# Rescheduling the early second layer norm and the last weight-transpose steps across all engines

A Trainium2 kernel in raw Bass, reviewed for correctness before it was run.

## The reference

~~~python
import numpy as np
import jax
import jax.numpy as jnp
def _softmax(x, axis=-1):
    return jax.nn.softmax(x, axis=axis)
def _gelu(x):
    return jax.nn.gelu(x, approximate=True)
def _silu(x):
    return jax.nn.silu(x)
def _sigmoid(x):
    return jax.nn.sigmoid(x)
def _layernorm(x, axis=-1, eps=1e-05):
    m = jnp.mean(x, axis=axis, keepdims=True)
    v = jnp.var(x, axis=axis, keepdims=True)
    return (x - m) / jnp.sqrt(v + eps)
def _scatter_add(tgt, idx, src, axis=0):
    return tgt.at[idx].add(src)
def _segment_sum(src, seg, n):
    return jax.ops.segment_sum(src, seg, n)
kernel_name = 'mk_xattn_ffn_d1_seqx_r4_6b01bd'
def setup_inputs(seed: int=0):
    np.random.seed(seed)
    _w = jnp.asarray
    def _rec_inputs():
        import jax
        import jax.numpy as jnp
        _rk = jax.random.key(seed)
        x = -0.0005207 + 1.001 * jax.random.normal(jax.random.fold_in(_rk, 1), (16, 128, 512), jnp.float32)
        _lenS = 128 - jax.random.randint(jax.random.fold_in(_rk, 7), (16,), 0, max(1, 128 // 4) + 1, jnp.int32)
        _lenS2 = 128 - jax.random.randint(jax.random.fold_in(_rk, 8), (16,), 0, max(1, 128 // 4) + 1, jnp.int32)
        _ctx_2048P = jax.random.normal(jax.random.fold_in(_rk, 11), (16, 16, 512), jnp.float32)
        _ctx_2048c = jax.random.dirichlet(jax.random.fold_in(_rk, 511), 0.3 * jnp.ones((16,), jnp.float32), (16, 128))
        _ctx_2048t = jnp.einsum('bsk,bkd->bsd', _ctx_2048c, _ctx_2048P)
        _ctx_2048t = _ctx_2048t * jax.lax.rsqrt(jnp.mean(jnp.square(_ctx_2048t)) + 1e-12) * 0.953939
        ctx_2048 = -0.000514642 + 1.00011 * (_ctx_2048t + 0.3 * jax.random.normal(jax.random.fold_in(_rk, 611), (16, 128, 512), jnp.float32))
        return (x, ctx_2048)
    x, ctx_2048 = _rec_inputs()
    def _L0_xattn_setup():
        import jax, jax.numpy as jnp
        import numpy as np
        from math import sqrt
        key = jax.random.key(seed)
        kq, kk, kv = jax.random.split(key, 3)
        B, D, N = (8, 128, 512)
        Q = jax.random.normal(kq, (B, D, N), dtype=jnp.float32)
        K = jax.random.normal(kk, (B, D, N), dtype=jnp.float32)
        V = jax.random.normal(kv, (B, D, N), dtype=jnp.float32)
        return {'Q': Q, 'K': K, 'V': V}
    _L0_xattn_all = _L0_xattn_setup()
    _L0_xattn_in = {k: v for k, v in _L0_xattn_all.items() if k in ()}
    del _L0_xattn_all
    def _L0_ffn_setup():
        import jax, jax.numpy as jnp
        import numpy as np
        GROUP_SIZE = 64
        def ternary_quant(w_fp32, g=GROUP_SIZE):
            w = w_fp32.astype(jnp.bfloat16)
            w_g = w.reshape(-1, g)
            scale = jnp.clip(jnp.mean(jnp.abs(w_g), axis=-1, keepdims=True), 1e-08, None)
            q = jnp.clip(jnp.round(w_g / scale), -1, 1)
            w_hat = (q * scale).reshape(w.shape)
            return w + jax.lax.stop_gradient(w_hat - w)
        def rms_norm(x):
            eps = jnp.finfo(x.dtype).eps.astype(jnp.float32)
            xf = x.astype(jnp.float32)
            inv = jax.lax.rsqrt(jnp.mean(xf * xf, axis=-1, keepdims=True) + eps)
            return (xf * inv).astype(x.dtype)
        key = jax.random.key(seed)
        k1, k2, k3 = jax.random.split(key, 3)
        B, S, D = (2, 512, 512)
        H = 4 * D
        x = jax.random.normal(k1, (B, S, D), dtype=jnp.float32).astype(jnp.bfloat16)
        w_gate_up = jax.random.normal(k2, (2 * H, D), dtype=jnp.float32) * 0.02
        w_proj = jax.random.normal(k3, (D, H), dtype=jnp.float32) * 0.02
        return {'x': x, 'w_gate_up': w_gate_up, 'w_proj': w_proj}
    _L0_ffn_all = _L0_ffn_setup()
    _L0_ffn_in = {k: v for k, v in _L0_ffn_all.items() if k in ('w_gate_up', 'w_proj')}
    del _L0_ffn_all
    return {'x': x, 'ctx_2048': ctx_2048, 'L0_ffn_w_gate_up': _L0_ffn_in['w_gate_up'], 'L0_ffn_w_proj': _L0_ffn_in['w_proj']}
def reference(x, ctx_2048, L0_ffn_w_gate_up, L0_ffn_w_proj):
    import jax
    import jax.numpy as jnp
    def _L0_xattn_ref(Q, K, V):
        import jax, jax.numpy as jnp
        import numpy as np
        from math import sqrt
        dk = Q.shape[1]
        x = jnp.einsum('bdn,bdm->bnm', Q, K) / sqrt(dk)
        score = jax.nn.sigmoid(x)
        out = jnp.einsum('bvn,bnm->bvm', V, score)
        return out
    def _L0_ffn_ref(x, w_gate_up, w_proj):
        import jax, jax.numpy as jnp
        import numpy as np
        GROUP_SIZE = 64
        def ternary_quant(w_fp32, g=GROUP_SIZE):
            w = w_fp32.astype(jnp.bfloat16)
            w_g = w.reshape(-1, g)
            scale = jnp.clip(jnp.mean(jnp.abs(w_g), axis=-1, keepdims=True), 1e-08, None)
            q = jnp.clip(jnp.round(w_g / scale), -1, 1)
            w_hat = (q * scale).reshape(w.shape)
            return w + jax.lax.stop_gradient(w_hat - w)
        def rms_norm(x):
            eps = jnp.finfo(x.dtype).eps.astype(jnp.float32)
            xf = x.astype(jnp.float32)
            inv = jax.lax.rsqrt(jnp.mean(xf * xf, axis=-1, keepdims=True) + eps)
            return (xf * inv).astype(x.dtype)
        wq_gu = ternary_quant(w_gate_up)
        gu = jnp.einsum('bsd,hd->bsh', x, wq_gu)
        gate, up = jnp.split(gu, 2, axis=-1)
        h = jax.nn.silu(gate) * up
        hn = rms_norm(h)
        wq_p = ternary_quant(w_proj)
        return jnp.einsum('bsh,dh->bsd', hn, wq_p)
    x = x + _L0_xattn_ref(_layernorm(x, axis=-1), ctx_2048, ctx_2048)
    x = x + _L0_ffn_ref(_layernorm(x, axis=-1), L0_ffn_w_gate_up, L0_ffn_w_proj)
    return x
_drawn_inputs = setup_inputs
def setup_inputs(seed=0):
    import zlib
    import numpy as np
    out = dict(_drawn_inputs(seed))
    spreads = {}
    factors = {}
    for name, (base, spread) in spreads.items():
        noise = np.random.default_rng([zlib.crc32(name.encode()), seed]).standard_normal(out[name].shape)
        drawn = base * np.exp(spread * noise) if base else spread * noise
        out[name] = jnp.asarray(drawn.astype(out[name].dtype))
    for name, factor in factors.items():
        out[name] = (out[name] * factor).astype(out[name].dtype)
    return out
~~~

## The kernel before

This version passed the check below.

~~~python
from contextlib import ExitStack
import concourse.bass as bass
from concourse import mybir
F32 = mybir.dt.float32
F32R = mybir.dt.float32r
F16 = mybir.dt.float16
BF16 = mybir.dt.bfloat16
U32 = mybir.dt.uint32
ALU = mybir.AluOpType
ACT = mybir.ActivationFunctionType
AX = mybir.AxisListType
P = 128
GROUP = 64
WAKE = (7, 3)
X_SCALE = 2048.0
BF16_1E8 = 1.0011717677116394e-08
LN_EPS = 1e-5
RMS_EPS = 2.0 ** -23
def wait(engine, semaphore, value):
    if isinstance(value, int) and value <= 0:
        return
    engine.wait_ge(semaphore, value)
def alone(engine, semaphore, value, made, count):
    engine.wait_ge(made, count)
    wait(engine, semaphore, value)
def row(tensor, i):
    if isinstance(i, int):
        return tensor[:, i, :]
    return tensor[:, bass.ds(i, 1), :].rearrange("p a n -> p (a n)")
def xattn_ffn(nc, x, ctx, w_gate_up, w_proj, out):
    B, S, D = x.shape
    H = w_proj.shape[1]
    KD = D // P
    HC = H // P
    TILES = B
    TPB = 4
    BLOCKS = TILES // TPB
    TOK = TPB * P
    W_COLS = 2 * D
    GPS = W_COLS // GROUP
    GU_STEPS = 2 * H // P // 2
    PER_J = 4
    NJ = HC // PER_J
    LAST = B - 1
    LN2_AT = B - TPB - 1
    LOOPED = LN2_AT // 2 * 2
    assert S == P and D == 512 and H == 4 * D and GU_STEPS == B
    with ExitStack() as stack:
        def sb(name, shape, dt, at=stack):
            return at.enter_context(nc.sbuf_tensor(name, shape, dt))
        def psum(name, shape, dt):
            return stack.enter_context(nc.psum_tensor(name, shape, dt))
        def sem(name):
            return stack.enter_context(nc.semaphore(name))
        X1 = sb("X1", [P, TILES, D], F32)
        WT = sb("WT", [P, 2 * H // P, D], BF16)
        x2T = sb("x2T", [P, 2 * TPB, 2 * D], F16)
        normed = [sb(f"normed{i}", [P, D], F32) for i in range(2)]
        x2_parts = sb("x2_parts", [P, 2, D], F16)
        w_in = [sb(f"w_in{i}", [P, W_COLS], BF16) for i in range(2)]
        w_abs = sb("w_abs", [P, W_COLS], BF16)
        w_q = [sb(f"w_q{i}", [P, W_COLS], BF16) for i in range(2)]
        scale_b = sb("scale_b", [P, W_COLS], BF16)
        half_b = sb("half_b", [P, W_COLS], BF16)
        w_sum = sb("w_sum", [P, GPS], F32)
        w_scale = sb("w_scale", [P, GPS], BF16)
        ident = sb("ident", [P, P], F32)
        ident16 = sb("ident16", [P, P], F16)
        identb = sb("identb", [P, P], BF16)
        ones = sb("ones", [P, 1], F32)
        sigmoid_table = sb("sigmoid_table", [P, 1], F32)
        silu_table = sb("silu_table", [P, 1], F32)
        neg_half = sb("neg_half", [P, TPB], F32)
        stats = sb("stats", [P, 6], F32)
        mean_var = [sb(f"mean_var{i}", [P, 2], F32) for i in range(2)]
        var_eps = [sb(f"var_eps{i}", [P, 1], F32) for i in range(2)]
        rstd = [sb(f"rstd{i}", [P, 1], F32) for i in range(2)]
        stats2 = sb("stats2", [P, 6], F32)
        mean_var2 = sb("mean_var2", [P, 2], F32)
        var_eps2 = sb("var_eps2", [P, 1], F32)
        rstd2 = sb("rstd2", [P, 1], F32)
        mean_sq = sb("mean_sq", [P, TPB], F32)
        inv_rms = sb("inv_rms", [P, TPB], F32)
        with ExitStack() as phase1:
            C = [sb(f"C{i}", [P, D], F32, phase1) for i in range(2)]
            scores = [sb(f"scores{i}", [P, KD, D], F32, phase1) for i in range(2)]
            VT = [sb(f"VT{i}", [P, D], F32, phase1) for i in range(2)]
            q_hi = [sb(f"q_hi{i}", [P, D], F32R, phase1) for i in range(2)]
            q_lo = [sb(f"q_lo{i}", [P, D], F32R, phase1) for i in range(2)]
            k_hi = [sb(f"k_hi{i}", [P, D], F32R, phase1) for i in range(2)]
            k_lo = [sb(f"k_lo{i}", [P, D], F32R, phase1) for i in range(2)]
            x2_early = sb("x2_early", [P, D], F32, phase1)
        with ExitStack() as phase2:
            h_hi = sb("h_hi", [P, HC, TOK], F32R, phase2)
            h_lo = sb("h_lo", [P, HC, TOK], F32R, phase2)
            WpT = sb("WpT", [P, HC, D], F32R, phase2)
            silu = [sb(f"silu{i}", [P, TOK], F32, phase2) for i in range(2)]
            h = [sb(f"h{i}", [P, TOK], F32, phase2) for i in range(2)]
            sq_acc = sb("sq_acc", [P, TOK], F32, phase2)
        pair = [psum(f"pair{i}", [P, 2, D], F32) for i in range(2)]
        acc = [psum(f"acc{i}", [P, D], F32) for i in range(2)]
        w_bank = psum("w_bank", [P, 2 * D], BF16)
        x_bank = psum("x_bank", [P, 2 * D], F16)
        attn_out, vt_bank = acc
        ss_bank = w_bank[:, 0:2 * TPB].bitcast(F32)
        x_in = [sem(f"x_in{i}") for i in range(2)]
        ctx_in = [sem(f"ctx_in{i}") for i in range(2)]
        wt_in = [sem(f"wt_in{i}") for i in range(2)]
        out_done = sem("out_done")
        ident_made, consts_made, idents_cast = sem("ident_made"), sem("consts_made"), sem("idents_cast")
        zeros_made = sem("zeros_made")
        s_stats, var_ready, rstd_ready, q_ready = sem("s_stats"), sem("var_ready"), sem("rstd_ready"), sem("q_ready")
        kh_ready, qh_ready, kl_ready, ql_ready = sem("kh_ready"), sem("qh_ready"), sem("kl_ready"), sem("ql_ready")
        vt_done, vt_ready = sem("vt_done"), sem("vt_ready")
        qk_done, sig_ready, av_done, res_ready = sem("qk_done"), sem("sig_ready"), sem("av_done"), sem("res_ready")
        wsum_ready, wscale_ready, wabs_ready, wb_ready, w_step, w_quant = (
            sem("wsum_ready"), sem("wscale_ready"), sem("wabs_ready"), sem("wb_ready"), sem("w_step"), sem("w_quant"))
        wt_done, wt_ready = sem("wt_done"), sem("wt_ready")
        s_stats2, var2_ready, rstd2_ready, x2_ready = sem("s_stats2"), sem("var2_ready"), sem("rstd2_ready"), sem("x2_ready")
        x2h_ready, x2l_ready, xt_done, xt_ready = sem("x2h_ready"), sem("x2l_ready"), sem("xt_done"), sem("xt_ready")
        gate_done, up_done, silu_ready, h_ready = sem("gate_done"), sem("up_done"), sem("silu_ready"), sem("h_ready")
        hh_ready, hl_ready, sq_ready, acc_ready = sem("hh_ready"), sem("hl_ready"), sem("sq_ready"), sem("acc_ready")
        ss_done, ms_ready, inv_ready = sem("ss_done"), sem("ms_ready"), sem("inv_ready")
        proj_done, out_ready = sem("proj_done"), sem("out_ready")
        ZEROED = 2
        FREE = 2
        def ln2_slot(b):
            return isinstance(b, int) and LN2_AT <= b < LN2_AT + TPB
        def batch(dram, b):
            if isinstance(b, int):
                return dram[b]
            return dram[bass.ds(b, 1)].rearrange("a s d -> (a s) d")
        wg_rows = w_gate_up.rearrange("(n t p) d -> n p t d", t=2, p=P)
        wp_rows = w_proj.rearrange("(j p) (f c) -> f j p c", p=P, c=W_COLS)
        WP_STEPS = wp_rows.shape[0] * wp_rows.shape[1]
        STEPS = GU_STEPS + WP_STEPS
        block = stack.enter_context(nc.Block())
        @block.sync
        def _(sp):
            def load(b, p):
                if not isinstance(b, int) or b >= 2:
                    sp.wait_ge(var_ready, b - 1)
                sp.dma_start(row(X1, b), batch(x, b)).then_inc(x_in[p], 16)
                if not isinstance(b, int) or b >= 2:
                    sp.wait_ge(kl_ready, b - 1)
                    sp.wait_ge(vt_done, b - 1)
                sp.dma_start(C[p][:, :], batch(ctx, b)).then_inc(ctx_in[p], 16)
            load(0, 0)
            load(1, 1)
            with sp.Fori(1, B // 2) as i:
                for p in range(2):
                    load(i * 2 + p, p)
            with sp.Fori(0, TILES) as t:
                sp.wait_ge(out_ready, t + 1)
                sp.dma_start(batch(out, t), row(X1, t)).then_inc(out_done, 16)
            sp.wait_ge(out_done, 16 * TILES)
        @block.gpsimd
        def _(pool):
            def load_w(n, p):
                wait(pool, w_quant, n - 1)
                src = wg_rows[n] if isinstance(n, int) else wg_rows[bass.ds(n, 1)].rearrange("a p t d -> (a p) t d")
                pool.dma_start(w_in[p][:, :].rearrange("p (t d) -> p t d", t=2), src).then_inc(wt_in[p], 16)
            def load_wp(j, f):
                wait(pool, w_quant, j * 2 + (GU_STEPS + f - 1))
                src = wp_rows[f, j] if isinstance(j, int) else wp_rows[f, bass.ds(j, 1)].rearrange("a p c -> (a p) c")
                pool.dma_start(w_in[f][:, :], src).then_inc(wt_in[f], 16)
            def rstd_of(b, p):
                pool.wait_ge(var_ready, b + 1)
                nc.gpsimd.tensor_tensor(rstd[p][:, :], var_eps[p][:, :], neg_half[:, 0:1], ALU.pow).then_inc(rstd_ready, 1)
            def k_low(b, p):
                pool.wait_ge(kh_ready, b + 1)
                nc.gpsimd.tensor_tensor(k_lo[p][:, :], C[p][:, :], k_hi[p][:, :].bitcast(F32),
                                        ALU.subtract).then_inc(kl_ready, 1)
            def low_parts(b, p):
                wait(pool, qk_done, 2 * (b - 1))
                k_low(b, p)
                pool.wait_ge(qh_ready, b + 1)
                nc.gpsimd.tensor_tensor(q_lo[p][:, :], normed[p][:, :], q_hi[p][:, :].bitcast(F32),
                                        ALU.subtract).then_inc(ql_ready, 1)
            def rstd2_of(t):
                pool.wait_ge(var2_ready, t + 1)
                nc.gpsimd.tensor_tensor(rstd2[:, :], var_eps2[:, :], neg_half[:, 0:1], ALU.pow).then_inc(rstd2_ready, 1)
            def x2_low(t, rows):
                pool.wait_ge(x2h_ready, t + 1)
                nc.gpsimd.tensor_tensor(x2_parts[:, 1, :], rows[:, :], x2_parts[:, 0, :],
                                        ALU.subtract).then_inc(x2l_ready, 1)
            load_w(0, 0)
            load_w(1, 1)
            nc.gpsimd.memset(ident[:, :], 0.0).then_inc(ident_made, 1)
            pool.wait_ge(ident_made, 1)
            nc.gpsimd.affine_select(out=ident[:, :], in_=ident[:, :], compare_op=ALU.not_equal, fill=1.0, base=0,
                                    pattern=[[-1, P]], channel_multiplier=1).then_inc(ident_made, 1)
            pool.wait_ge(consts_made, 2)
            rstd_of(0, 0)
            k_low(0, 0)
            rstd_of(1, 1)
            def slot(b, p):
                if not isinstance(b, int) or b + 1 <= LAST:
                    low_parts(b + 1, 1 - p)
                if ln2_slot(b - 1):
                    x2_low(b - 1 - LN2_AT, x2_early)
                if not isinstance(b, int) or b + 2 <= LAST:
                    rstd_of(b + 2, p)
                if ln2_slot(b):
                    rstd2_of(b - LN2_AT)
                if isinstance(b, int) and b == LAST:
                    load_wp(0, 0)
                elif not isinstance(b, int) or b >= 1:
                    load_w(b + 1, 1 - p)
            for b in range(4):
                slot(b, b % 2)
            with pool.Fori(2, LOOPED // 2) as i:
                slot(i * 2, 0)
                slot(i * 2 + 1, 1)
            for b in range(LOOPED, B):
                slot(b, b % 2)
            load_wp(0, 1)
            def ffn_block(b):
                first = isinstance(b, int) and b == 0
                last = isinstance(b, int) and b == BLOCKS - 1
                alone(pool, ss_done, b, consts_made, 2)
                nc.gpsimd.memset(sq_acc[:, :], 0.0).then_inc(acc_ready, ZEROED)
                def chunks(j, more=False):
                    for cc in range(PER_J):
                        g = b * HC + j * PER_J + cc
                        if more and cc in (1, 3):
                            load_wp(j + 1, cc // 2)
                        if first:
                            pool.wait_ge(hh_ready, g + 1)
                            nc.gpsimd.tensor_tensor(row(h_lo, j * PER_J + cc), h[cc % 2][:, :],
                                                    row(h_hi, j * PER_J + cc).bitcast(F32),
                                                    ALU.subtract).then_inc(hl_ready, 1)
                        pool.wait_ge(sq_ready, g + 1)
                        pool.wait_ge(acc_ready, g + (b + 1) * ZEROED)
                        nc.gpsimd.tensor_tensor(sq_acc[:, :], sq_acc[:, :], silu[cc % 2][:, :], ALU.add).then_inc(acc_ready, 1)
                        if cc == 0 and not first and not last:
                            rstd2_of((b + 1) * TPB + j)
                        if cc == 1 and not first and not last:
                            x2_low((b + 1) * TPB + j, normed[0])
                if first:
                    with pool.Fori(0, NJ - 1) as j:
                        chunks(j, True)
                    chunks(NJ - 1)
                    rstd2_of(TPB)
                    x2_low(TPB, normed[0])
                    rstd2_of(TPB + 1)
                else:
                    with pool.Fori(0, NJ) as j:
                        chunks(j)
                pool.wait_ge(ms_ready, b + 1)
                nc.gpsimd.tensor_tensor(inv_rms[:, :], mean_sq[:, :], neg_half[:, :], ALU.pow).then_inc(inv_ready, 1)
                if first:
                    for t in range(TPB + 1, 2 * TPB):
                        if t > TPB + 1:
                            rstd2_of(t)
                        x2_low(t, normed[0])
            ffn_block(0)
            with pool.Fori(1, BLOCKS - 1) as b:
                ffn_block(b)
            ffn_block(BLOCKS - 1)
        @block.scalar
        def _(act):
            def kq_high(b, p, landed):
                k_high(b, p, landed)
                q_high(b, p)
            def k_high(b, p, landed):
                wait(act, qk_done, 2 * (b - 1))
                act.wait_ge(ctx_in[p], landed)
                nc.scalar.activation(k_hi[p][:, :], C[p][:, :], ACT.Copy).then_inc(kh_ready, 1)
            def q_high(b, p):
                act.wait_ge(q_ready, b + 1)
                nc.scalar.activation(q_hi[p][:, :], normed[p][:, :], ACT.Copy).then_inc(qh_ready, 1)
            def vt_out(b, p):
                act.wait_ge(vt_done, b + 1)
                wait(act, av_done, b - 1)
                nc.scalar.activation(VT[p][:, :], vt_bank[:, :], ACT.Copy).then_inc(vt_ready, 1)
            def spread_scales(n):
                act.wait_ge(wscale_ready, n + 1)
                wait(act, w_step, n * 4 - 2)
                s = w_scale[:, :].unsqueeze(2).broadcast_to([P, GPS, GROUP])
                nc.scalar.activation(half_b[:, :].rearrange("p (g e) -> p g e", e=GROUP), s, ACT.Copy,
                                     scale=0.5).then_inc(wb_ready, 1)
                nc.scalar.activation(scale_b[:, :].rearrange("p (g e) -> p g e", e=GROUP), s,
                                     ACT.Copy).then_inc(wb_ready, 1)
            def wt_out(n):
                act.wait_ge(wt_done, n + 1)
                dst = WT[:, bass.ds(n * 2, 2), :] if not isinstance(n, int) else WT[:, 2 * n:2 * n + 2, :]
                nc.scalar.activation(dst.rearrange("p a n -> p (a n)"), w_bank[:, :], ACT.Copy).then_inc(wt_ready, 1)
            def x2_high(t, rows):
                act.wait_ge(x2_ready, t + 1)
                wait(act, xt_done, t)
                nc.scalar.activation(x2_parts[:, 0, :], rows[:, :], ACT.Copy).then_inc(x2h_ready, 1)
            def xt_out(t, at):
                act.wait_ge(xt_done, t + 1)
                nc.scalar.activation(row(x2T, at), x_bank[:, :], ACT.Copy).then_inc(xt_ready, 1)
            act.wait_ge(consts_made, 1)
            nc.scalar.activation(sigmoid_table[:, :], ones[:, :], ACT.Sigmoid)
            kq_high(0, 0, 16)
            k_high(1, 1, 16)
            vt_out(0, 0)
            q_high(1, 1)
            def slot(b, p, half):
                if not isinstance(b, int) or 2 <= b + 1 <= LAST:
                    kq_high(b + 1, 1 - p, 16 * (half + 1 + p))
                if ln2_slot(b - 1):
                    x2_high(b - 1 - LN2_AT, x2_early)
                if ln2_slot(b - 2):
                    xt_out(b - 2 - LN2_AT, b - 2 - LN2_AT)
                if not isinstance(b, int) or b >= 1:
                    vt_out(b, p)
                for i in range(2):
                    act.wait_ge(qk_done, b * 2 + i + 1)
                    nc.scalar.activation(scores[p][:, 2 * i:2 * i + 2, :], pair[i][:, :, :], ACT.Sigmoid,
                                         scale=float(S) ** -0.5).then_inc(sig_ready, 1)
                if not isinstance(b, int) or b >= 2:
                    wt_out(b - 2)
                spread_scales(b)
            for b in range(4):
                slot(b, b % 2, b // 2)
            with act.Fori(2, LOOPED // 2) as i:
                slot(i * 2, 0, i)
                slot(i * 2 + 1, 1, i)
            for b in range(LOOPED, B):
                slot(b, b % 2, b // 2)
            xt_out(TPB - 1, TPB - 1)
            wt_out(LAST - 1)
            def ffn_block(b, at_next):
                first = isinstance(b, int) and b == 0
                last = isinstance(b, int) and b == BLOCKS - 1
                def chunks(j):
                    for cc in range(PER_J):
                        g = b * HC + j * PER_J + cc
                        p = cc % 2
                        act.wait_ge(gate_done, g + 1)
                        act.wait_ge(acc_ready, g + (b * ZEROED + 1))
                        nc.scalar.activation(silu[p][:, :], pair[p][:, 0, :], ACT.Silu,
                                             scale=1.0 / X_SCALE).then_inc(silu_ready, 1)
                        if first and cc in (0, 2):
                            spread_scales(j * 2 + (GU_STEPS + cc // 2))
                            if cc == 2:
                                wp_out(j, 0)
                            elif isinstance(j, int):
                                wt_out(GU_STEPS - 1)
                            else:
                                wp_out(j - 1, 1)
                        act.wait_ge(h_ready, g + 1 + FREE)
                        if first:
                            nc.scalar.activation(row(h_hi, j * PER_J + cc), h[p][:, :], ACT.Copy).then_inc(hh_ready, 1)
                        nc.scalar.activation(silu[p][:, :], h[p][:, :], ACT.Square).then_inc(sq_ready, 1)
                        if cc == 1 and not first and not last:
                            x2_high((b + 1) * TPB + j, normed[0])
                        if cc == 3 and not first and not last:
                            xt_out((b + 1) * TPB + j, at_next * TPB + j)
                if first:
                    chunks(0)
                    with act.Fori(1, NJ) as j:
                        chunks(j)
                    wp_out(NJ - 1, 1)
                    for u in range(TPB):
                        x2_high(TPB + u, normed[0])
                        xt_out(TPB + u, at_next * TPB + u)
                else:
                    with act.Fori(0, NJ) as j:
                        chunks(j)
            def wp_out(j, f):
                act.wait_ge(wt_done, j * 2 + (GU_STEPS + f + 1))
                dst = WpT[:, 8 * f:8 * f + 8, bass.ds(j * P, P)]
                nc.scalar.activation(dst, w_bank[:, :].rearrange("p (c d) -> p c d", d=P), ACT.Copy).then_inc(wt_ready, 1)
            nc.scalar.activation(silu_table[:, :], ones[:, :], ACT.Silu)
            ffn_block(0, 1)
            with act.Fori(1, BLOCKS - 1) as b:
                ffn_block(b, b - 1)
            ffn_block(BLOCKS - 1, 0)
        @block.vector
        def _(dve):
            def ln1_stats(b, p, landed):
                dve.wait_ge(x_in[p], landed)
                nc.vector.bn_stats(stats[:, :], row(X1, b)).then_inc(s_stats, 1)
                dve.wait_ge(s_stats, b * 2 + 1)
            def ln1_variance(b, p):
                nc.vector.bn_aggr(mean_var[p][:, :], stats[:, :]).then_inc(s_stats, 1)
                dve.wait_ge(s_stats, b * 2 + 2)
                nc.vector.tensor_scalar(var_eps[p][:, :], mean_var[p][:, 1:2], LN_EPS, None,
                                        ALU.add).then_inc(var_ready, 1)
            def ln1_apply(b, p):
                dve.wait_ge(rstd_ready, b + 1)
                wait(dve, ql_ready, b - 1)
                nc.vector.tensor_scalar(normed[p][:, :], row(X1, b), mean_var[p][:, 0:1], rstd[p][:, :],
                                        ALU.subtract, ALU.mult).then_inc(q_ready, 1)
            def residual(b):
                dve.wait_ge(av_done, b + 1)
                nc.vector.tensor_tensor(row(X1, b), row(X1, b), attn_out[:, :], ALU.add).then_inc(res_ready, 1)
            def group_scales(n, p, landed):
                dve.wait_ge(wt_in[p], landed)
                nc.vector.tensor_reduce(w_sum[:, :], w_in[p][:, :].rearrange("p (g e) -> p g e", e=GROUP), AX.X, ALU.add,
                                        apply_absolute_value=True).then_inc(wsum_ready, 1)
            def round_scales(n):
                dve.wait_ge(wsum_ready, n + 1)
                wait(dve, wb_ready, n * 2)
                nc.vector.tensor_scalar(w_scale[:, :], w_sum[:, :], 1.0 / GROUP, BF16_1E8, ALU.mult,
                                        ALU.max).then_inc(wscale_ready, 1)
            def magnitudes(n, p):
                wait(dve, w_quant, n)
                nc.vector.tensor_scalar(w_abs[:, :].bitcast(U32), w_in[p][:, :].bitcast(U32), 0x7FFF7FFF, None,
                                        ALU.bitwise_and).then_inc(wabs_ready, 1)
            def q_mask(n, p):
                wait(dve, wt_done, n - 1)
                dve.wait_ge(wb_ready, n * 2 + 1)
                dve.wait_ge(wabs_ready, n + 1)
                nc.vector.tensor_tensor(w_q[p][:, :], w_abs[:, :], half_b[:, :], ALU.is_gt).then_inc(w_step, 1)
            def q_hat(n, p):
                dve.wait_ge(wb_ready, n * 2 + 2)
                dve.wait_ge(w_step, n * 4 + 1)
                nc.vector.tensor_tensor(w_q[p][:, :], w_q[p][:, :], scale_b[:, :], ALU.mult).then_inc(w_step, 1)
            def q_minus(n, p):
                dve.wait_ge(w_step, n * 4 + 2)
                nc.vector.tensor_tensor(w_q[p][:, :], w_q[p][:, :], w_abs[:, :], ALU.subtract).then_inc(w_step, 1)
            def q_plus(n, p):
                dve.wait_ge(w_step, n * 4 + 3)
                nc.vector.tensor_tensor(w_q[p][:, :], w_q[p][:, :], w_abs[:, :], ALU.add).then_inc(w_step, 1)
            def q_sign(n, p):
                dve.wait_ge(w_step, n * 4 + 4)
                nc.vector.scalar_tensor_tensor(w_q[p][:, :].bitcast(U32), w_in[p][:, :].bitcast(U32), 0x80008000,
                                               w_q[p][:, :].bitcast(U32), ALU.bitwise_and,
                                               ALU.bitwise_or).then_inc(w_quant, 1)
            def ln2_stats(t):
                wait(dve, rstd2_ready, t)
                nc.vector.bn_stats(stats2[:, :], row(X1, t)).then_inc(s_stats2, 1)
                dve.wait_ge(s_stats2, t * 2 + 1)
            def ln2_variance(t):
                nc.vector.bn_aggr(mean_var2[:, :], stats2[:, :]).then_inc(s_stats2, 1)
                dve.wait_ge(s_stats2, t * 2 + 2)
                nc.vector.tensor_scalar(var_eps2[:, :], mean_var2[:, 1:2], X_SCALE ** -2, LN_EPS * X_SCALE ** -2,
                                        ALU.mult, ALU.add).then_inc(var2_ready, 1)
            def ln2_apply(t, rows):
                dve.wait_ge(rstd2_ready, t + 1)
                wait(dve, x2l_ready, t)
                nc.vector.tensor_scalar(rows[:, :], row(X1, t), mean_var2[:, 0:1], rstd2[:, :],
                                        ALU.subtract, ALU.mult).then_inc(x2_ready, 1)
            def ln2(t, rows):
                ln2_stats(t)
                ln2_variance(t)
                ln2_apply(t, rows)
            nc.vector.memset(ones[:, :], 1.0).then_inc(consts_made, 1)
            nc.vector.memset(neg_half[:, :], -0.5).then_inc(consts_made, 1)
            nc.vector.memset(x2T[:, 0, :], 0.0).then_inc(zeros_made, 1)
            ln1_stats(0, 0, 16)
            ln1_variance(0, 0)
            dve.wait_ge(ident_made, 2)
            nc.vector.tensor_copy(ident16[:, :], ident[:, :]).then_inc(idents_cast, 1)
            nc.vector.tensor_copy(identb[:, :], ident[:, :]).then_inc(idents_cast, 1)
            ln1_apply(0, 0)
            ln1_stats(1, 1, 16)
            ln1_variance(1, 1)
            dve.wait_ge(qh_ready, 1)
            nc.vector.tensor_tensor(q_lo[0][:, :], normed[0][:, :], q_hi[0][:, :].bitcast(F32),
                                    ALU.subtract).then_inc(ql_ready, 1)
            ln1_apply(1, 1)
            def slot(b, p, half):
                if not isinstance(b, int) or 2 <= b + 1 <= LAST:
                    ln1_apply(b + 1, 1 - p)
                if not isinstance(b, int) or 2 <= b <= LN2_AT:
                    residual(b - 2)
                step = not isinstance(b, int) or b >= 1
                if step:
                    q_mask(b - 1, 1 - p)
                ahead = not isinstance(b, int) or b + 2 <= LAST
                if ahead:
                    ln1_stats(b + 2, p, 16 * (half + 2))
                if step:
                    q_hat(b - 1, 1 - p)
                if ahead:
                    ln1_variance(b + 2, p)
                if ln2_slot(b):
                    ln2_stats(b - LN2_AT)
                if step:
                    q_minus(b - 1, 1 - p)
                if ln2_slot(b):
                    ln2_variance(b - LN2_AT)
                group_scales(b, p, 16 * (half + 1))
                if step:
                    q_plus(b - 1, 1 - p)
                round_scales(b)
                if step:
                    q_sign(b - 1, 1 - p)
                if isinstance(b, int) and LN2_AT <= b <= LAST:
                    residual(b - 1)
                magnitudes(b, p)
                if ln2_slot(b):
                    ln2_apply(b - LN2_AT, x2_early)
            for b in range(4):
                slot(b, b % 2, b // 2)
            with dve.Fori(2, LOOPED // 2) as i:
                slot(i * 2, 0, i)
                slot(i * 2 + 1, 1, i)
            for b in range(LOOPED, B):
                slot(b, b % 2, b // 2)
            dve.sem_inc(h_ready, FREE)
            dve.sem_inc(hl_ready, FREE)
            n = GU_STEPS - 1
            q_mask(n, 1)
            q_hat(n, 1)
            q_minus(n, 1)
            group_scales(n + 1, 0, 16 * ((n + 1) // 2 + 1))
            q_plus(n, 1)
            round_scales(n + 1)
            q_sign(n, 1)
            magnitudes(n + 1, 0)
            residual(LAST)
            def ffn_block(b):
                first = isinstance(b, int) and b == 0
                last = isinstance(b, int) and b == BLOCKS - 1
                def chunks(j, end=False):
                    for cc in range(PER_J):
                        c = j * PER_J + cc
                        g = b * HC + j * PER_J + cc
                        p = cc % 2
                        n = j * 2 + (GU_STEPS + cc // 2)
                        more = not (end and cc >= 2)
                        f = cc // 2
                        if cc == 0 and not first and not last:
                            ln2_stats((b + 1) * TPB + j)
                        dve.wait_ge(silu_ready, g + 1)
                        dve.wait_ge(up_done, g + 1)
                        dve.wait_ge(hl_ready, g + 1)
                        nc.vector.tensor_tensor(h[p][:, :], silu[p][:, :], pair[p][:, 1, :], ALU.mult).then_inc(h_ready, 1)
                        if cc == 0 and not first and not last:
                            ln2_variance((b + 1) * TPB + j)
                        if not first:
                            dve.wait_ge(h_ready, g + 1 + FREE)
                            nc.vector.tensor_copy(row(h_hi, c), h[p][:, :]).then_inc(hh_ready, 1)
                            if cc == 1 and not last:
                                ln2_apply((b + 1) * TPB + j, normed[0])
                            dve.wait_ge(hh_ready, g + 1)
                            nc.vector.tensor_tensor(row(h_lo, c), h[p][:, :], row(h_hi, c).bitcast(F32),
                                                    ALU.subtract).then_inc(hl_ready, 1)
                        if first and p == 0:
                            q_mask(n, f)
                            q_hat(n, f)
                            q_minus(n, f)
                            if more:
                                group_scales(n + 1, 1 - f, j * 16 + 16 * ((GU_STEPS + 1 + cc // 2) // 2 + 1))
                            q_plus(n, f)
                            if more:
                                round_scales(n + 1)
                            if not more:
                                q_sign(n, f)
                        if first and p == 1 and more:
                            q_sign(n, f)
                            magnitudes(n + 1, 1 - f)
                if first:
                    with dve.Fori(0, NJ - 1) as j:
                        chunks(j)
                    chunks(NJ - 1, end=True)
                    ln2(TPB, normed[0])
                    ln2(TPB + 1, normed[0])
                else:
                    with dve.Fori(0, NJ) as j:
                        chunks(j)
                dve.wait_ge(ss_done, b + 1)
                nc.vector.tensor_scalar(mean_sq[:, :], ss_bank, 1.0 / H, RMS_EPS * X_SCALE ** 2,
                                        ALU.mult, ALU.add).then_inc(ms_ready, 1)
                dve.wait_ge(inv_ready, b + 1)
                for u in range(TPB):
                    t = b * TPB + u
                    dve.wait_ge(proj_done, t + 1)
                    nc.vector.scalar_tensor_tensor(row(X1, t), acc[u % 2][:, :], inv_rms[:, u:u + 1], row(X1, t),
                                                   ALU.mult, ALU.add).then_inc(out_ready, 1)
                    if first and u < TPB - 2:
                        ln2(TPB + u + 2, normed[0])
            ffn_block(0)
            with dve.Fori(1, BLOCKS - 1) as b:
                ffn_block(b)
            ffn_block(BLOCKS - 1)
        @block.tensor
        def _(pe):
            def transpose_ctx(b, p, landed):
                pe.wait_ge(ctx_in[p], landed)
                wait(pe, vt_ready, b)
                for n in range(KD):
                    last = nc.tensor.transpose(vt_bank[:, n * P:(n + 1) * P], C[p][:, n * P:(n + 1) * P], ident[:, :])
                last.then_inc(vt_done, 1)
            def qk_first():
                order = ((q_hi, qh_ready, k_hi, kh_ready), (q_hi, qh_ready, k_lo, kl_ready), (q_lo, ql_ready, k_hi, kh_ready))
                for a, (left, left_ready, right, right_ready) in enumerate(order):
                    pe.wait_ge(left_ready, 1)
                    pe.wait_ge(right_ready, 1)
                    for n in range(KD):
                        last = nc.tensor.matmul(pair[n // 2][:, n % 2, :], left[0][:, n * P:(n + 1) * P], right[0][:, :],
                                                start=(a == 0), stop=(a == 2))
                        if a == 2 and n % 2:
                            last.then_inc(qk_done, 1)
            def qk(b, p):
                pe.wait_ge(kl_ready, b + 1)
                pe.wait_ge(ql_ready, b + 1)
                for i in range(2):
                    wait(pe, sig_ready, b * 2 + i - 1)
                    for r in range(2):
                        n = slice((2 * i + r) * P, (2 * i + r + 1) * P)
                        for a, (left, right) in enumerate(((q_hi, k_hi), (q_hi, k_lo), (q_lo, k_hi))):
                            last = nc.tensor.matmul(pair[i][:, r, :], left[p][:, n], right[p][:, :],
                                                    start=(a == 0), stop=(a == 2))
                    last.then_inc(qk_done, 1)
            def transpose_w(n, p):
                pe.wait_ge(w_quant, n + 1)
                wait(pe, wt_ready, n)
                for k in range(W_COLS // P):
                    last = nc.tensor.transpose(w_bank[:, k * P:(k + 1) * P], w_q[p][:, k * P:(k + 1) * P], identb[:, :])
                last.then_inc(wt_done, 1)
            def attend(b, p):
                pe.wait_ge(sig_ready, b * 2 + 2)
                pe.wait_ge(vt_ready, b + 1)
                wait(pe, res_ready, b)
                for n in range(KD):
                    last = nc.tensor.matmul(attn_out[:, :], VT[p][:, n * P:(n + 1) * P], scores[p][:, n, :],
                                            start=(n == 0), stop=(n == KD - 1))
                last.then_inc(av_done, 1)
            def transpose_x2(t):
                pe.wait_ge(x2l_ready, t + 1)
                wait(pe, xt_ready, t)
                for part in range(2):
                    for k in range(KD):
                        at = (part * KD + k) * P
                        last = nc.tensor.transpose(x_bank[:, at:at + P], x2_parts[:, part, k * P:(k + 1) * P],
                                                   ident16[:, :])
                last.then_inc(xt_done, 1)
            def slot(b, p, half):
                transpose_ctx(b, p, 16 * (half + 1))
                qk(b, p)
                if not isinstance(b, int) or b >= 2:
                    transpose_w(b - 2, p)
                attend(b - 1, 1 - p)
                if ln2_slot(b - 1):
                    transpose_x2(b - 1 - LN2_AT)
            def wake(count):
                for _ in range(count):
                    nc.tensor.matmul(attn_out[:, :], x2T[:, 0, :P], x2T[:, 0, :D], start=True, stop=True)
            pe.wait_ge(zeros_made, 1)
            wake(WAKE[0])
            pe.wait_ge(ident_made, 2)
            transpose_ctx(0, 0, 16)
            wake(WAKE[1])
            qk_first()
            pe.wait_ge(idents_cast, 2)
            for b in range(1, 4):
                slot(b, b % 2, b // 2)
            with pe.Fori(2, LOOPED // 2) as i:
                slot(i * 2, 0, i)
                slot(i * 2 + 1, 1, i)
            for b in range(LOOPED, B):
                slot(b, b % 2, b // 2)
            transpose_w(LAST - 1, 0)
            attend(LAST, 1)
            def ffn_block(b, at):
                first = isinstance(b, int) and b == 0
                last_block = isinstance(b, int) and b == BLOCKS - 1
                with pe.Fori(0, NJ) as j:
                    pe.wait_ge(xt_ready, b * TPB + TPB)
                    for cc in range(PER_J):
                        g = b * HC + j * PER_J + cc
                        p = cc % 2
                        pe.wait_ge(h_ready, g + (FREE - 1))
                        for side, done in ((0, gate_done), (1, up_done)):
                            w = row(WT, j * PER_J + (side * HC + cc))
                            for k in range(KD):
                                for part in range(2):
                                    n = (part * KD + k) * P
                                    rows = (x2T[:, at * TPB:(at + 1) * TPB, n:n + P] if isinstance(at, int)
                                            else x2T[:, bass.ds(at * TPB, TPB), n:n + P])
                                    last = nc.tensor.matmul(pair[p][:, side, :], w[:, k * P:(k + 1) * P], rows,
                                                            start=(k == 0 and part == 0),
                                                            stop=(k == KD - 1 and part == 1))
                            last.then_inc(done, 1)
                        if first and cc in (0, 2):
                            transpose_w(j * 2 + (GU_STEPS - 1 + cc // 2), 1 - cc // 2)
                        if cc == PER_J - 1 and not first and not last_block:
                            transpose_x2((b + 1) * TPB + j)
                if first:
                    pe.wait_ge(wt_ready, STEPS - 1)
                for u in range(TPB):
                    wait(pe, out_ready, b * TPB + (u - 1))
                    for c in range(HC):
                        if first and u == 0 and c == HC // 2 - 3:
                            transpose_w(STEPS - 1, 1)
                        if first and u == 0 and c == HC // 2:
                            pe.wait_ge(wt_ready, STEPS)
                        if u == 0:
                            pe.wait_ge(hl_ready, b * HC + (c + 1 + FREE))
                        for part, rows in enumerate((h_hi, h_lo)):
                            last = nc.tensor.matmul(acc[u % 2][:, :], rows[:, c, u * P:(u + 1) * P], WpT[:, c, :],
                                                    start=(c == 0 and part == 0), stop=(c == HC - 1 and part == 1))
                        if first and u == TPB - 1 and c == HC // 2 - 1:
                            transpose_x2(2 * TPB - 1)
                    last.then_inc(proj_done, 1)
                    if u == 0:
                        pe.wait_ge(acc_ready, (b + 1) * (HC + ZEROED))
                        wait(pe, ms_ready, b)
                        for v in range(TPB):
                            ss = nc.tensor.matmul(ss_bank[:, v:v + 1], sq_acc[:, v * P:(v + 1) * P], ones[:, :],
                                                  start=True, stop=True)
                        ss.then_inc(ss_done, 1)
                    if first and u < TPB - 1:
                        transpose_x2(TPB + u)
            pe.wait_ge(wt_ready, GU_STEPS - 1)
            ffn_block(0, 0)
            with pe.Fori(1, BLOCKS - 1) as b:
                ffn_block(b, b * -1 + 2)
            ffn_block(BLOCKS - 1, 1)
def kernel(x, ctx_2048, L0_ffn_w_gate_up, L0_ffn_w_proj):
    import numpy as np
    import concourse.bacc as bacc
    from concourse.bass_utils import run_bass_kernel_spmd
    nc = bacc.Bacc("TRN2", target_bir_lowering=False, num_devices=1)
    arrays, args = {}, []
    for name, a in (("x", x), ("ctx", ctx_2048), ("w_gate_up", L0_ffn_w_gate_up), ("w_proj", L0_ffn_w_proj)):
        arrays[name] = np.ascontiguousarray(a)
        args.append(nc.dram_tensor(name, arrays[name].shape, mybir.dt.from_np(arrays[name].dtype),
                                   kind="ExternalInput").ap())
    args.append(nc.dram_tensor("out", arrays["x"].shape, F32, kind="ExternalOutput").ap())
    xattn_ffn(nc, *args)
    return run_bass_kernel_spmd(nc, [arrays], core_ids=[0]).results[0]["out"]
~~~

## The change

The change takes the early second layer norm off the critical path of the attention slots. `x2_early` becomes two buffers, so VectorE can normalise tile t while the parts of tile t-1 are still being split. The split and evacuation move to later points in their slots, and the transpose moves into the next slot, right after `qk`. In the first FFN block, the last `w_proj` transpose and its evacuation move forward: ScalarE peels the last trip of its loop and copies the final `WpT` piece inside that trip, so the first projection waits less.

~~~diff
--- before.py
+++ after.py
@@ -88,9 +88,9 @@
             q_hi = [sb(f"q_hi{i}", [P, D], F32R, phase1) for i in range(2)]
             q_lo = [sb(f"q_lo{i}", [P, D], F32R, phase1) for i in range(2)]
             k_hi = [sb(f"k_hi{i}", [P, D], F32R, phase1) for i in range(2)]
             k_lo = [sb(f"k_lo{i}", [P, D], F32R, phase1) for i in range(2)]
-            x2_early = sb("x2_early", [P, D], F32, phase1)
+            x2_early = [sb(f"x2_early{i}", [P, D], F32, phase1) for i in range(2)]
         with ExitStack() as phase2:
             h_hi = sb("h_hi", [P, HC, TOK], F32R, phase2)
             h_lo = sb("h_lo", [P, HC, TOK], F32R, phase2)
             WpT = sb("WpT", [P, HC, D], F32R, phase2)
@@ -196,18 +196,18 @@
             rstd_of(1, 1)
             def slot(b, p):
                 if not isinstance(b, int) or b + 1 <= LAST:
                     low_parts(b + 1, 1 - p)
-                if ln2_slot(b - 1):
-                    x2_low(b - 1 - LN2_AT, x2_early)
                 if not isinstance(b, int) or b + 2 <= LAST:
                     rstd_of(b + 2, p)
                 if ln2_slot(b):
                     rstd2_of(b - LN2_AT)
                 if isinstance(b, int) and b == LAST:
                     load_wp(0, 0)
                 elif not isinstance(b, int) or b >= 1:
                     load_w(b + 1, 1 - p)
+                if ln2_slot(b - 1):
+                    x2_low(b - 1 - LN2_AT, x2_early[(b - 1 - LN2_AT) % 2])
             for b in range(4):
                 slot(b, b % 2)
             with pool.Fori(2, LOOPED // 2) as i:
                 slot(i * 2, 0)
@@ -301,20 +301,20 @@
             q_high(1, 1)
             def slot(b, p, half):
                 if not isinstance(b, int) or 2 <= b + 1 <= LAST:
                     kq_high(b + 1, 1 - p, 16 * (half + 1 + p))
-                if ln2_slot(b - 1):
-                    x2_high(b - 1 - LN2_AT, x2_early)
-                if ln2_slot(b - 2):
-                    xt_out(b - 2 - LN2_AT, b - 2 - LN2_AT)
                 if not isinstance(b, int) or b >= 1:
                     vt_out(b, p)
                 for i in range(2):
                     act.wait_ge(qk_done, b * 2 + i + 1)
                     nc.scalar.activation(scores[p][:, 2 * i:2 * i + 2, :], pair[i][:, :, :], ACT.Sigmoid,
                                          scale=float(S) ** -0.5).then_inc(sig_ready, 1)
                 if not isinstance(b, int) or b >= 2:
                     wt_out(b - 2)
+                if ln2_slot(b - 2):
+                    xt_out(b - 2 - LN2_AT, b - 2 - LN2_AT)
+                if ln2_slot(b - 1):
+                    x2_high(b - 1 - LN2_AT, x2_early[(b - 1 - LN2_AT) % 2])
                 spread_scales(b)
             for b in range(4):
                 slot(b, b % 2, b // 2)
             with act.Fori(2, LOOPED // 2) as i:
@@ -326,9 +326,9 @@
             wt_out(LAST - 1)
             def ffn_block(b, at_next):
                 first = isinstance(b, int) and b == 0
                 last = isinstance(b, int) and b == BLOCKS - 1
-                def chunks(j):
+                def chunks(j, end=False):
                     for cc in range(PER_J):
                         g = b * HC + j * PER_J + cc
                         p = cc % 2
                         act.wait_ge(gate_done, g + 1)
@@ -342,8 +342,10 @@
                             elif isinstance(j, int):
                                 wt_out(GU_STEPS - 1)
                             else:
                                 wp_out(j - 1, 1)
+                        if end and cc == 3:
+                            wp_out(j, 1)
                         act.wait_ge(h_ready, g + 1 + FREE)
                         if first:
                             nc.scalar.activation(row(h_hi, j * PER_J + cc), h[p][:, :], ACT.Copy).then_inc(hh_ready, 1)
                         nc.scalar.activation(silu[p][:, :], h[p][:, :], ACT.Square).then_inc(sq_ready, 1)
@@ -352,11 +354,11 @@
                         if cc == 3 and not first and not last:
                             xt_out((b + 1) * TPB + j, at_next * TPB + j)
                 if first:
                     chunks(0)
-                    with act.Fori(1, NJ) as j:
+                    with act.Fori(1, NJ - 1) as j:
                         chunks(j)
-                    wp_out(NJ - 1, 1)
+                    chunks(NJ - 1, end=True)
                     for u in range(TPB):
                         x2_high(TPB + u, normed[0])
                         xt_out(TPB + u, at_next * TPB + u)
                 else:
@@ -431,11 +433,11 @@
                 nc.vector.bn_aggr(mean_var2[:, :], stats2[:, :]).then_inc(s_stats2, 1)
                 dve.wait_ge(s_stats2, t * 2 + 2)
                 nc.vector.tensor_scalar(var_eps2[:, :], mean_var2[:, 1:2], X_SCALE ** -2, LN_EPS * X_SCALE ** -2,
                                         ALU.mult, ALU.add).then_inc(var2_ready, 1)
-            def ln2_apply(t, rows):
+            def ln2_apply(t, rows, buffers=1):
                 dve.wait_ge(rstd2_ready, t + 1)
-                wait(dve, x2l_ready, t)
+                wait(dve, x2l_ready, t + 1 - buffers)
                 nc.vector.tensor_scalar(rows[:, :], row(X1, t), mean_var2[:, 0:1], rstd2[:, :],
                                         ALU.subtract, ALU.mult).then_inc(x2_ready, 1)
             def ln2(t, rows):
                 ln2_stats(t)
@@ -486,9 +488,9 @@
                 if isinstance(b, int) and LN2_AT <= b <= LAST:
                     residual(b - 1)
                 magnitudes(b, p)
                 if ln2_slot(b):
-                    ln2_apply(b - LN2_AT, x2_early)
+                    ln2_apply(b - LN2_AT, x2_early[(b - LN2_AT) % 2], buffers=2)
             for b in range(4):
                 slot(b, b % 2, b // 2)
             with dve.Fori(2, LOOPED // 2) as i:
                 slot(i * 2, 0, i)
@@ -626,13 +628,13 @@
                 last.then_inc(xt_done, 1)
             def slot(b, p, half):
                 transpose_ctx(b, p, 16 * (half + 1))
                 qk(b, p)
+                if ln2_slot(b - 2):
+                    transpose_x2(b - 2 - LN2_AT)
                 if not isinstance(b, int) or b >= 2:
                     transpose_w(b - 2, p)
                 attend(b - 1, 1 - p)
-                if ln2_slot(b - 1):
-                    transpose_x2(b - 1 - LN2_AT)
             def wake(count):
                 for _ in range(count):
                     nc.tensor.matmul(attn_out[:, :], x2T[:, 0, :P], x2T[:, 0, :D], start=True, stop=True)
             pe.wait_ge(zeros_made, 1)
@@ -648,8 +650,9 @@
                 slot(i * 2, 0, i)
                 slot(i * 2 + 1, 1, i)
             for b in range(LOOPED, B):
                 slot(b, b % 2, b // 2)
+            transpose_x2(TPB - 1)
             transpose_w(LAST - 1, 0)
             attend(LAST, 1)
             def ffn_block(b, at):
                 first = isinstance(b, int) and b == 0
@@ -679,9 +682,9 @@
                     pe.wait_ge(wt_ready, STEPS - 1)
                 for u in range(TPB):
                     wait(pe, out_ready, b * TPB + (u - 1))
                     for c in range(HC):
-                        if first and u == 0 and c == HC // 2 - 3:
+                        if first and u == 0 and c == HC // 4:
                             transpose_w(STEPS - 1, 1)
                         if first and u == 0 and c == HC // 2:
                             pe.wait_ge(wt_ready, STEPS)
                         if u == 0:
~~~

## The check

The check is the build for the chip, then a run in the instruction-level simulator with its race detector on. The run must end, and the outputs must be finite and agree with the reference within bounds. The ways it can end:

A. it passes
B. a data race: two accesses to the same memory (SBUF, PSUM or DRAM) that nothing orders, a PSUM bank conflict among them
C. a semaphore race: a wait that different increments can meet, or an increment or clear that is not ordered with a wait and can change what the wait sees
D. deadlock or hang: instructions wait on each other for ever, whether the build finds the cycle, the simulator stops, or the run times out
E. NaN or inf turns up in an output or on the way
F. wrong values: finite, but they differ from the reference by more than the check allows
G. a read of memory that was never written or still holds another tile's data, or an access out of bounds
H. the build refuses the kernel: no space, an operand or instruction that the hardware rules do not allow, or a check of the builder such as low-precision accumulation
I. the chip stops the program with an error

## The review, before the run

Constants: B=16, LN2_AT=11, LOOPED=10, HC=16, NJ=4, GU_STEPS=16, STEPS=24.

**Early LN2 (slots 11 to 15).**
- `x2_early[t % 2]` is rewritten after `wait(dve, x2l_ready, t + 1 - buffers)`, that is, once `x2_low(t-2)` is done. `x2_low` itself waits for `x2h_ready`, so both readers have finished. Safe.
- `x2_parts`: `x2_high(t)` waits `xt_done >= t`, and `x2_low(t)` follows through `x2h_ready`. Safe.
- `x_bank`: `transpose_x2(t)` waits `xt_ready >= t`. Safe.
- Slot order: `transpose_x2(b-13)` in PE slot b needs `x2_low` from Pool slot b-1, which needs `x2_high` from ScalarE slot b-1. In ScalarE slot b, `x2_high(b-12)` needs `xt_done >= b-12` from PE slot b, which is issued before `transpose_w`. There is no cycle. The tail `transpose_x2(3)` matches `xt_out(TPB - 1, TPB - 1)`.
- Space: phase1 grows from 42 to 44 KiB per partition under a 106 KiB phase2. `x2_early[1]` now overlays `h_lo` chunk 5. Pool writes that chunk only after the chain `x2l_ready`, `xt_done`, `xt_ready`, `gate_done`, `hh_ready`. Safe.

**Moved last transpose.** `transpose_w(23, 1)` at c=4 needs `w_quant >= 24`, which VectorE gives at j=3, cc=2, and `wt_ready >= 23`. ScalarE holds at cc=3 in `wp_out(3, 1)` for `wt_done >= 24`. After its gate and up loop PE reaches c=4 needing only `wt_ready >= 23`, which ScalarE gives at cc=2, and early `hl_ready` values, so there is no deadlock. `pe.wait_ge(wt_ready, STEPS)` at c=8 still guards the second half of `WpT`.

**Peeled ScalarE trip: least trust.** `chunks` picks its cc=0 evacuation by the Python type of j:

`elif isinstance(j, int): wt_out(GU_STEPS - 1)` / `else: wp_out(j - 1, 1)`

Before the change only j=0 was an int. Now `chunks(NJ - 1, end=True)` passes the int 3. The evacuations needed are n=15, 16 (j=0), 17, 18 (j=1), 19, 20 (j=2), 21, 22 (j=3), then 23. At j=3, cc=0 the code emits `wt_out(15)` again instead of `wp_out(2, 1)`, which is n=21.

Consequences:
1. The wait becomes `wt_done >= 16`, long since met, instead of `>= 22`. PE issues `transpose_w(21, 1)` into `w_bank` after the gate and up matmuls of g=12. ScalarE's earlier waits in that trip are `gate_done >= 13`, `acc_ready`, `wscale_ready >= 23` and `w_step >= 86`. None of them follows that transpose, since `gate_done` 13 comes before it in PE order. ScalarE's read of `w_bank` and PE's write are therefore unordered, on one PSUM bank. The Trainium skill's PSUM page says such overlap of two engines is a hardware error, not something the chip arbitrates.
2. The copy lands in `WT[:, 30:32, :]`, the up weights for g=14 and g=15. PE reads them two chunks later. Its `h_ready >= 15` reaches back only to the h of g=12, whose silu precedes the stray copy. This is a second unordered pair, and the weights are wrong.
3. `WpT[:, 8:16, 256:384]` is never written. That region lies above the phase1 overlay, so the projection from c=8 would read memory that was never written.

`wt_ready` still counts one increment per step, so nothing hangs to expose the mistake. Consequence 1 comes first in time, and the race detector should stop there. The unwritten read would come only in the projection.

**Other.** The VectorE peel already used `end` correctly, because its step n comes from j arithmetic with no type test. `bass.ds(j * P, P)` with int j is legal. Dtypes and shapes are unchanged.

Chances: A 2%, B 86%, C 2%, D 2%, E 2%, F 2%, G 3%, H 1%, I 0%.

Forecast: B.

## The result

The version failed with a data race.

~~~text
PsumBankConflict: PSUM bank conflict (core 0): PE WRITE(w_bank) and the earlier Activation READ(w_bank) both use PSUM bank 6, partitions 0-31, and nothing orders them: the earlier instruction is Activation instruction #195 and engine PE is only synchronized with Activation instructions through #189. Two engines may not access one 2048-byte PSUM bank within the same 32-partition quadrant at the same time, reads included and whether or not their bytes overlap (here partitions 0-127 on Activation and 0-127 on PE): the bank is one single-ported RAM per partition and the hardware does not arbitrate. On trn2 the NEFF runs to completion and NRT reports TRAINIUM_NC_ERROR_TYPE_PSUM_COLLISION (NRT_EXEC_COMPLETED_WITH_ERR, code 1004), a colliding read can return corrupted data and a colliding Activation or DVE write is mostly dropped; measured for every pairing of a PE write, an Activation read or write and a DVE read or write in one block, clean across quadrants and across banks. Order the two with a semaphore wait, or put them on different banks. (neuron-cc's scheduler fences such pairs, in a pass concourse does not run; Tile serializes the accesses to each PSUM bank.)
Prior Instruction I-979 : ACT Activation wait:S[wt_done]>=16 out=[dt.bfloat16@WT_set+15360:[[16384, 128], [1, 1024]]] in=[dt.bfloat16@w_bank_set:[[1024, 128], [1, 1024]], 0, 1, 0] func=ActivationFunctionType.Copy  update:S[wt_ready]++1
Current Instruction I-2821 :  PE Matmult wait:S[wt_ready]>=R[PE_tmp_2818] out=[dt.bfloat16@w_bank_set:[[1024, 128], [1, 128]]] in=[dt.bfloat16@identb_set:[[128, 128], [1, 128]], dt.bfloat16@w_q1_set:[[1024, 128], [1, 128]]] start_tensor_calc=True stop_tensor_calc=True is_transpose=True tile_size=(128, 128) tile_position=(0, 0) 
~~~

## The repair

A later version passed the same check. Against the failing version:

~~~diff
--- before.py
+++ after.py
@@ -339,7 +339,7 @@
                             spread_scales(j * 2 + (GU_STEPS + cc // 2))
                             if cc == 2:
                                 wp_out(j, 0)
-                            elif isinstance(j, int):
+                            elif isinstance(j, int) and j == 0:
                                 wt_out(GU_STEPS - 1)
                             else:
                                 wp_out(j - 1, 1)
~~~

## Why

**The fault.** In `chunks` on ScalarE, the evacuation made at cc=0 is chosen by the Python type of j:

`elif isinstance(j, int):` / `wt_out(GU_STEPS - 1)` / `else:` / `wp_out(j - 1, 1)`

Before the change, only `chunks(0)` passed an int, so the type test stood for "first trip". The change peels the last trip as `chunks(NJ - 1, end=True)`, which passes the int 3. In that trip, cc=0 emits `wt_out(15)` a second time and `wp_out(2, 1)`, the evacuation of step 21, is never emitted.

**The two instructions in the message.** The prior one waits `S[wt_done]>=16` and writes `WT_set+15360`, which is 30 × 512, so `WT[:, 30:32, :]`. That fits both copies of `wt_out(15)`, and the count decides between them.
- ScalarE issues 136 activations before the FFN: 6 in the preamble; 4, 7, 9 × 8, 8, 9, 10, 10 and 8 in slots 0 to 15; and 2 after them.
- The `silu_table` activation is #137.
- Each of the first-block trips j=0 to 2 holds 6 + 3 + 6 + 3 = 18, so they end at #191.
- In the peeled trip the silu of g=12 is #192, `spread_scales(22)` is #193 and #194, and the stray copy is #195.

The current instruction reads `w_q1` with a register-held wait. In the PE loop that is cc=0, step 2j + 15. ScalarE's #192 needed `gate_done` 13, so PE is in j=3 and the step is 21.

**Why nothing orders them.** `transpose_w(21, 1)` waits for `w_quant` ≥ 22 and `wt_ready` ≥ 21.
- The twenty-first `wt_ready` increment is `wp_out(2, 0)`, in trip j=2.
- The twenty-second `w_quant` increment is `q_sign(21, ...)`. VectorE issues it after waiting for the silu of g=11, which is #189.

So PE knows ScalarE through #189, as the tool says. In the other direction, the stray copy's `wt_done` wait was met long before, so it does not wait for step 21's transpose. The read and the write of bank 6 are unordered.

**Why nothing hangs.** The stray copy still adds one to `wt_ready`, so later waits are met.

**The repair.** `elif isinstance(j, int) and j == 0:` sends j=3 to `wp_out(2, 1)`.
- That call waits for `wt_done` ≥ 22, so its read follows the transpose of step 21. `transpose_w(22, 0)` waits for `wt_ready` ≥ 22, so it follows the read.
- The right data now goes to `WpT[:, 8:16, 256:384]`, and `WT` is left alone. This cures the fault rather than silencing the check.
- It is the only line changed, and the version passes. The two `x2_early` buffers, the moved LN2 steps and the earlier last transpose therefore had no part in the failure, and the peel had a part only through the type of the index it passes.

**Not settled.** The run stopped at the first conflict. The overwritten up weights and the unwritten `WpT` piece follow from the code, and no run shows their effect on the output.

## On a chip

Yes. By the code alone, the output would be wrong even without a collision, because the stray copy overwrites the up weights in `WT[:, 30:32, :]` and `WpT[:, 8:16, 256:384]` is never filled. If the read and the write also overlap in time, the Trainium skill's PSUM page says the run completes with status 1004 and the colliding read mostly returns wrong data; whether they would overlap on a chip is not shown.

## The review in hindsight

The review was right in letter, cause and order of failure. The deciding step was to list the evacuations each trip must make (15 and 16, then 17 and 18, and so on) and compare them with what the branch emits when j is the int 3: "At j=3, cc=0 the code emits `wt_out(15)` again instead of `wp_out(2, 1)`, which is n=21." It then checked every wait ScalarE had made in that trip against the place of `transpose_w(21, 1)` in PE order, and found none that follows it. The tool's pair is exactly that one.

One side claim is too wide. The review calls the stray write and PE's reads of the weights of g=14 and g=15 an unordered pair on the strength of `h_ready >= 15`. That wait belongs to g=14. For g=15 the wait is 16, which reaches the h of g=13, and the silu of g=13 comes after the stray copy in ScalarE's order. Only the read for g=14 is unordered; for g=15 the weights are wrong but ordered. This does not touch the forecast.

## What to carry to other kernels

When a trip is peeled off a hardware loop, its index changes from a register to a Python int. Search the loop body for every `isinstance` test on that index, and ask whether the test means "static" or "first trip". Then list, per step number, which transpose fills a shared PSUM bank and which evacuation empties it. An evacuation emitted in place of another that increments the same semaphore can keep all the counts right, as here, so a hang need not expose it.
